# A change to a kernel

A Trainium2 kernel in raw Bass. Each change is traced through the code before it is run; then its result is given, and at the end why.

## The inputs

From the reference program:

~~~python
kernel_name = 'mk_macaron_d1_jaxref_r8_5dbe2b'
~~~

The reference program's inputs, by name, type and shape:

~~~text
L0_attn_hidden_tokens: float32 [8, 512, 128]
L0_attn_W_in: float32 [128, 644]
L0_attn_conv_w: float32 [384, 4]
L0_attn_conv_b: float32 [384]
L0_attn_dt_bias: float32 [4]
L0_attn_A_log: float32 [4]
L0_attn_D_param: float32 [4]
L0_attn_norm_w: float32 [256]
L0_attn_W_out: float32 [256, 128]
L0_attn_rms_w: float32 [128]
L0_attn_mlp_w1: float32 [128, 512]
L0_attn_mlp_b1: float32 [512]
L0_attn_mlp_w2: float32 [512, 128]
L0_attn_mlp_b2: float32 [128]
L0_ffn_ln1_w: float32 [128]
L0_ffn_ln1_b: float32 [128]
L0_ffn_ln2_w: float32 [128]
L0_ffn_ln2_b: float32 [128]
L0_ffn_conv_w: float32 [128, 1, 3]
L0_ffn_attn_w: float32 [128, 384]
L0_ffn_proj_w: float32 [128, 128]
L0_ffn_router_w: float32 [128, 4]
L0_ffn_expert_wv: float32 [4, 128, 1024]
L0_ffn_expert_proj: float32 [4, 512, 128]
~~~

## The kernel

This version passes the check below. Parts that the changes do not touch are left out, as marked.

~~~python
import concourse.bass as bass
from concourse import mybir
from contextlib import ExitStack
F32 = mybir.dt.float32
BF16 = mybir.dt.bfloat16
I32 = mybir.dt.int32
ALU = mybir.AluOpType
ACT = mybir.ActivationFunctionType
AX_X = mybir.AxisListType.X
P = 128
EPS = 1e-5
HEADS, HD = 16, 8
GROUP = 4
GROUPS = HEADS // GROUP
HALF = 64
# ... lines 16 to 18 left out
K_ROWS = ((2, 3, 4), (1, 5), (0,))
MROW = 6 * HD
SHIFTS = 2
KROW = MROW + SHIFTS
STACK_DMAS = 24
# ... lines 24 to 29 stand in the diff
MLP = 512
ATANH_TERMS = 8
PACK = {}
# ... lines 33 to 39 stand in the diff
NO_FILL = ("stats", "norm", "high", "mid", "low", "pv_last", "e_stats", "e_norm", "store", "gather", "combine", "load",
           "conv", "step_size", "BC", "xs", "mh_var", "mh_norm")
FRONT = [("stats",), ("norm",), ("hT",), ("qk", 0), ("qk", 1), ("v",), ("high",), ("mid",), ("low",)]
# ... lines 43 to 53 left out
def expert_steps():
    steps = [("hb", 0)]
    for u in range(UNITS):
        steps += [("gate", u), ("value", u)]
        if u == 0:
# ... lines 59 to 67 stand in the diff
             ("z", 1), ("conv", 1), ("step_size",), ("BC",), ("sums",), ("xs", 0), ("xs", 1), ("xsT", 0), ("xsT", 1), ("BT",), ("G",)]
            + [("decay", j) for j in range(4)] + [("state", j) for j in range(3)] + [("head_decay", j) for j in range(1, 4)]
            + [("Y0",), ("Y1",)]
            + [("sumsq",), ("out",), ("mh_var",), ("mh_norm",), ("hT",)] + [("up", c) for c in range(4)]
            + [("mlp",), ("back",)])
# ... lines 73 to 79 stand in the diff
    if half == 0:
        return row if row < LAG else 2 * row - LAG
    return 2 * row + LAG + 1 if row < rows - LAG else rows + row
def turn(i, rows):
    def steps(stage, row, half=0, first=0, last=None):
        at = ffn(half, row, rows) if stage != "M" else row
        here = 0 <= row < rows
        return [(stage, at, row, half, step) if here else None for step in STEPS[stage][first:last]]
    return [steps("F", i - LAG, 1) + steps("F", i + 1),
            steps("C", i) + steps("C", i - LAG, 1),
            steps("B", i - LAG - 1, 1) + steps("B", i),
            steps("M", i - 1, first=M_CUT) + steps("M", i, last=M_CUT),
            steps("E", i - LAG - 1, 1) + steps("E", i),
# ... lines 93 to 108 stand in the diff
def fills(order):
    pieces, whole, count = {}, {}, [0, 0]
    for _, stage, at, _, _, step in order:
        mine = whole.setdefault((stage, at), {}) if stage in "EM" else pieces.setdefault(at, {})
        if step[0] not in NO_FILL:
# ... lines 114 to 118 left out
    for lane, stage, at, row, half, _ in order:
# ... lines 120 to 122 left out
    assert all(next(stage, None) is None for stage in running.values())
XROWS = 5
def build_program(nc, A):
    NB, T, C = A["x"].shape
    NT = T // P
# ... lines 128 to 133 stand in the diff
        def sb(name, shape, dt=F32):
            return ctx.enter_context(nc.sbuf_tensor(name, shape, dt))
# ... lines 136 to 140 left out
        ident = sb("ident", [P, P])
        identb = sb("identb", [P, P], BF16)
        upto = sb("upto", [P, P])
        after = sb("after", [P, P])
        ones = sb("ones", [P, P])
        spots = sb("spots", [P, 4, P], BF16)
        ramps = sb("ramps", [P, 2, HALF], BF16)
        cosT = sb("cosT", [P, 512])
        sinT = sb("sinT", [P, 512])
# ... lines 150 to 156 stand in the diff
        w1 = sb("w1", [P, MLP])
        w2 = sb("w2", [P, 4, P])
        negA = sb("negA", [P, MH])
        tie = sb("tie", [P, EXPERTS])
# ... lines 161 to 163 left out
        before = sb("before", [P, EXPERTS, EXPERTS, 4])
# ... lines 165 to 167 left out
        def v(name, k=0, n=1):
            a = PACK[name][0] + k
            return vec[:, a:a + n]
        X = [sb(f"x{k}", [P, 4, P]) for k in range(XROWS)]
# ... lines 172 to 184 left out
        high = [sb(f"high{k}", [P, T], BF16) for k in range(2)]
        midl = [sb(f"mid{k}", [P, T], BF16) for k in range(2)]
        low = [sb(f"low{k}", [P, T], BF16) for k in range(2)]
        stk = [[sb(f"stq{k}", [P, 8, T], BF16), sb(f"stk{k}", [P, 8, T], BF16)] for k in range(2)]
# ... lines 189 to 195 left out
        yT = sb("yT", [P, T])
        u1 = [sb(f"u1_{k}", [P, 4, P]) for k in range(2)]
# ... lines 198 to 201 left out
        e_hn = u
# ... lines 203 to 207 left out
        tiles_before = sb("tiles_before", [P, EXPERTS, EXPERTS, 4])
        base = sb("base", [P, EXPERTS])
        place = sb("place", [P, 4, EXPERTS])
        passed = sb("passed", [P, UNITS, EXPERTS - 1])
# ... lines 212 to 222 stand in the diff
        m_pw = sb("m_pw", [P, 4])
        m_r = sb("m_r", [P, 4])
        mu = sb("mu", [P, 4, P])
        uT = sb("uT", [P, T])
# ... lines 227 to 232 left out
        BT = sb("BT", [NS, T])
# ... lines 234 to 254 left out
        ga = [scratch[:, T * k:T * (k + 1)] for k in range(4)]
        gb, gt = ([conv[:, q + k] for k in range(2)] for q in (0, 2))
# ... lines 257 to 273 stand in the diff
        block = ctx.enter_context(nc.Block())
        def used(eng, freed, steps, fill):
            for slot in range(len(freed)):
                counts = [t // len(freed) + 2 for t in steps if t % len(freed) == slot]
# ... lines 278 to 283 left out
        def w_used(eng, *steps, fill=None):
            used(eng, w_freed, steps, fill)
# ... lines 286 to 292 left out
        def row_ready(eng, row, half):
            if half:
                eng.wait_ge(s["m_x"], row + 1)
            else:
                eng.wait_ge(s["x_loaded"], 16 * (row + 1))
# ... lines 298 to 307 left out
                return [(k - 2, 1, 0, 384), (k - 2, 3, 384, 128)]
            return [(q, 2, 256 * q, 256) for q in range(2)]
# ... lines 310 to 323 stand in the diff
                def stack(side, piece, product):
                    for a in range(2):
                        first = HALF * a + HD * product
                        sp.dma_start(stk[n % 2][side][first:first + HD, :, :],
                                     piece[side][HALF * a:HALF * a + HALF, :]).then_inc(s["a_stacked"], 16)
                for task in FRONT:
                    kind = task[0]
                    if kind == "high" and n >= 2:
                        sp.wait_ge(s["a_filled"], a_fill[n - 2]["exp", GROUPS - 1, TILES - 1] + 1)
# ... lines 333 to 342 stand in the diff
                    if task[0] == "shift":
                        g = task[1]
                        sp.wait_ge(s["a_shiftT"], n * GROUPS + g + 1)
                        for piece in range(SHIFTS):
                            sp.dma_start(stk[n % 2][0][MROW + piece:P:HALF, 2 * g:2 * g + 2, :],
                                         shiftT[GROUP * piece:GROUP * (piece + 1), :]).then_inc(s["a_shifted"], 16)
# ... lines 349 to 355 left out
            def loads_of(n, row, half):
                sp.wait_ge(s["e_scattered"], 64 * (n + 1))
                if n > 0:
                    sp.wait_ge(s["w_filled"], w_fill["E", n - 1]["value", UNITS - 1] + 1)
                sp.dma_start(hb[:], hd[n % 2].rearrange("(u p) c -> p u c", p=P)).then_inc(s["e_loaded"], 16)
                yield
            def gather(n, row, half):
                tiles = od[n % 2].rearrange("(u p) c -> p u c", p=P)
                if n >= 2:
                    sp.wait_ge(s["e_gathered"], 64 * (n - 1))
                for k, (first, last) in enumerate(((0, PART), (PART, UNITS))):
                    w_used(sp, w_fill["E", n]["down", last - 1])
                    sp.dma_start(tiles[:, first:last], ob[:, first:last]).then_inc(s["e_stored"], 16)
                    yield
                yield
                if half:
                    sp.wait_ge(s["e_x"], n + 1)
                    sp.dma_start(out_v[row:row + 1].rearrange("b p j c -> p (b j) c"),
                                 X[row % XROWS][:]).then_inc(s["out_stored"], 16)
                    if row + XROWS < NB:
                        sp.wait_ge(s["out_stored"], 16 * (row + 1))
                        sp.wait_ge(s["x_loaded"], 16 * (row + XROWS))
                        load(row + XROWS)
                yield
            def mamba(i, row, half):
# ... lines 381 to 386 stand in the diff
                sp.dma_start(dst[:], src).then_inc(s["weights_loaded"], 16)
# ... lines 388 to 396 stand in the diff
        def _(pe):
            def transpose4(dst, src, ind):
                for j in range(4):
                    last = pe.transpose(dst(j), src(j), ind)
                return last
            def front(n, row, half):
                for task in FRONT:
# ... lines 404 to 408 left out
                    if kind == "qk":
                        ring, _, _ = p_slot(t)
                        p_used(pe, fill=t)
                    else:
                        flat, _, _ = w_slot(t)
# ... lines 414 to 417 left out
                    elif kind == "qk":
                        side = task[1]
# ... lines 420 to 431 left out
            def core(n, row, half):
# ... lines 433 to 444 left out
                def masked(ring, by_key, blocks, diagonal):
                    at = [2 * diagonal(c, w) // P for _, _, c, w in blocks]
                    for part in range(2):
                        for a in range(2):
                            rows = slice(HALF * a, HALF * a + HALF)
                            bank = ring[:, a, :].rearrange("p (b w) -> p b w", w=HALF)
                            dst = (bank[:, at[0] + part, :] if len(at) == 1 else
# ... lines 452 to 456 left out
                for task in CORE:
# ... lines 458 to 463 left out
                    if paired(task):
                        ring, _, _ = p_slot(t)
                        p_used(pe, fill=t)
                    else:
                        flat, _, _ = w_slot(t)
                        w_used(pe, fill=t)
                    if kind == "max":
                        _, g, k = task
# ... lines 472 to 474 left out
                        for q, j, c, w in max_blocks(k):
                            for a in range(2):
                                rows = slice(HALF * a, HALF * a + MROW)
                                last = pe.matmul(ring[:, a, c:c + w], stq[rows, 2 * g + q, j * P:(j + 1) * P],
                                                 stk_[rows, 2 * g + q, 0:w], start=False, stop=True, skip_group_check=True)
                    elif kind == "shift":
                        g = task[1]
                        pe.wait_ge(s["a_shift"], n * GROUPS + g + 1)
                        dst = flat[0:GROUP * SHIFTS, 0:T // 2].bitcast(BF16)
                        last = transpose4(lambda j: dst[:, j * P:(j + 1) * P], lambda j: shift[:, j, :], identb[:])
                    elif kind == "exp":
                        _, g, k = task
# ... lines 487 to 489 left out
                        for q, kb, c, w in exp_blocks(k):
                            for a in range(2):
                                rows = slice(HALF * a, HALF * a + KROW)
# ... lines 493 to 504 left out
            def back(n, row, half):
                for task in BACK:
# ... lines 507 to 511 left out
                    flat, _, _ = w_slot(t)
                    reads = {("yT",): [("back", GROUPS - 1)], ("proj",): [("yT",)], ("logits",): [("e_hT",)]}.get(task, [])
# ... lines 514 to 540 left out
                    last.then_inc(s["w_filled"], 1)
# ... lines 542 to 547 left out
            def experts(n, row, half):
# ... lines 549 to 551 left out
                expert = []
                for task in EXPERT:
                    t = step.get(task)
                    kind, u = task
                    ring, _, _ = w_slot(t)
# ... lines 557 to 566 stand in the diff
                            pe.wait_ge(s["e_tile"], n + 1)
                            pe.reg_load(numbers, tile_e[n % 2][0:1, :])
                            expert = [pe.snap(number, min_val=0, max_val=EXPERTS - 1) for number in numbers]
                            pe.wait_ge(s["e_loaded"], 16 * (n + 1))
                        for k, tile in enumerate(range(PART * u, min(PART * (u + 1), UNITS))):
# ... lines 572 to 583 stand in the diff
            def mamba(i, row, half):
                step = w_fill["M", i]
                def chunk(ring, w, src, n0, m=P):
                    return pe.matmul(ring, w[:, n0:n0 + m], src[:], start=True, stop=True)
# ... lines 588 to 597 left out
                for task in MAMBA:
# ... lines 599 to 603 left out
                    ring, _, _ = w_slot(t)
                    reads = {"xbc": [step["uT",]], "up": [step["hT",]]}.get(kind, [])
                    if task == ("state", 0):
                        reads = [step["BT",]]
                    elif kind == "Y0":
                        reads = [step["xsT", 0], step["xsT", 1]] + [step["state", j] for j in range(3)]
                    elif kind == "back":
                        reads = [step["mlp",]]
# ... lines 612 to 684 left out
                    last.then_inc(s["w_filled"], 1)
                    yield
            numbers = [pe.alloc_register(f"expert{u}") for u in range(UNITS)]
            pe.wait_ge(s["const_loaded"], 16 * len(loads))
            pe.wait_ge(s["setup_dve2"], 1)
            schedule(order, {"F": front, "C": core, "B": back, "E": experts, "M": mamba, "G": gather, "L": loads_of})
        @block.scalar
# ... lines 692 to 697 stand in the diff
                    if kind == "hT":
                        t = a_fill[n][task]
                        flat, freed, filled = w_slot(t)
                        act.wait_ge(s["w_filled"], filled)
                        act.activation(hT[:, 2:], flat[:], ACT.Identity, scale=v("ln1_w"), bias=v("ln1_b")).then_inc(freed, 1)
                    elif kind == "high":
                        if n > 0:
                            act.wait_ge(s["a_stacked"], n * STACK_DMAS * 16)
# ... lines 706 to 715 stand in the diff
                    act.wait_ge(s["a_pv"], (n * GROUPS + g + 1) * len(PRODUCTS))
                    if g > 0:
# ... lines 718 to 720 left out
                    copy(osb[:], obank[:]).then_inc(s["a_osb"], 1)
                for task in CORE:
                    kind = task[0]
                    if kind in ("shift", "exp"):
                        ring, freed, filled = (p_slot if kind == "exp" else w_slot)(a_fill[n][task])
                        act.wait_ge(s["a_filled" if kind == "exp" else "w_filled"], filled)
                    if kind == "shift":
                        copy(shiftT[:], ring[0:GROUP * SHIFTS, 0:T // 2].bitcast(BF16)).then_inc(s["a_shiftT"], 1)
                        act.wait_ge(s["a_shiftT"], n * GROUPS + task[1] + 1)
                        act.sem_inc(freed, 1)
                    elif kind == "exp":
                        _, g, k = task
# ... lines 733 to 741 left out
            def back(n, row, half):
                for task in BACK:
# ... lines 744 to 749 left out
                    elif kind == "e_hT":
                        act.activation(e_hT[:], flat[:], ACT.Identity, scale=v("ln2_w"), bias=v("ln2_b")).then_inc(freed, 1)
# ... lines 752 to 757 left out
            def experts(n, row, half):
                step = w_fill["E", n]
                for task in EXPERT:
                    t = step.get(task)
                    kind, u = task
                    if t is not None and kind != "value":
                        ring, freed, filled = w_slot(t)
                        act.wait_ge(s["w_filled"], filled)
                    if kind == "hb":
                        first, last = PART * u, min(PART * (u + 1), UNITS)
# ... lines 768 to 778 stand in the diff
                        copy(ob[:, u, :], ring[:, 0:P]).then_inc(freed, 1)
                    yield
            def mamba(i, row, half):
                step = w_fill["M", i]
                for task in MAMBA:
# ... lines 784 to 787 left out
                    if kind in ("uT", "xbc", "z", "sums", "BT", "decay", "head_decay", "hT", "up", "mlp"):
                        act.wait_ge(s["w_filled"], filled)
                    if kind == "uT":
                        copy(uT[:], ring[:]).then_inc(freed, 1)
# ... lines 792 to 847 left out
        def _(pool):
# ... lines 849 to 857 left out
            def core(n, row, half):
                src, mv, rstd = X[row % XROWS], a_mv[n % 2], a_r[n % 2]
# ... lines 860 to 871 left out
            def back(n, row, half):
                for task in BACK:
                    if task[0] == "e_stats":
                        rsqrt(e_r, e_pw, s["e_var"], n + 1, s["e_rstd"])
                    elif task[0] == "rank":
                        pool.wait_ge(s["e_slot"], n + 1)
                        if n >= 2:
                            pool.wait_ge(s["e_loaded"], 16 * (n - 1))
                        else:
                            pool.wait_ge(s["e_zeroed"], 32)
                        for j in range(4):
                            pool.indirect_dma_start(hd[n % 2], bass.IndirectOffsetOnAxis(slot[n % 2][:, j:j + 1], 0),
                                                    e_hn[:, j, :], None).then_inc(s["e_scattered"], 16)
                    yield
            def gather(n, row, half):
                for task in GATHER:
                    if task[0] == "gather":
                        pool.wait_ge(s["e_stored"], 32 * (n + 1))
                        if n > 0:
                            pool.wait_ge(s["e_x"], n)
                        for j in range(4):
                            pool.indirect_dma_start(got[:, j, :], None, od[n % 2],
                                                    bass.IndirectOffsetOnAxis(slot[n % 2][:, j:j + 1], 0)).then_inc(s["e_gathered"], 16)
                    yield
# ... lines 896 to 902 stand in the diff
                for task in MAMBA:
                    t = step.get(task)
# ... lines 905 to 932 left out
                    elif kind == "mh_var":
                        rsqrt(m_r, m_pw, s["m_var3"], i + 1, s["m_rstd3"])
                        pool.tensor_tensor(tmp[:], mh[:], x1[:], ALU.add).then_inc(s["m_tmp"], 1)
# ... lines 936 to 938 left out
            for e in range(EXPERTS):
                pool.memset(tie[:, e:e + 1], float(EXPERTS - e)).then_inc(s["setup_pool"], 1)
# ... lines 941 to 943 left out
            pool.memset(vx[0][:, :, :, HD:HD + 1], 1.0).then_inc(s["setup_pool"], 1)
            pool.memset(vx[1][:, :, :, HD:HD + 1], 1.0).then_inc(s["setup_pool"], 1)
            pool.memset(hb[:].rearrange("p u c -> p (u c)"), 0.0).then_inc(s["setup_pool"], 1)
            pool.memset(before[:].rearrange("p e f k -> p (e f k)"), 0.0).then_inc(s["setup_pool"], 1)
            pool.wait_ge(s["setup_pool"], 14)
            for e in range(1, EXPERTS):
# ... lines 950 to 955 stand in the diff
            def linker(sem, per, n):
                count = [0]
                def link(ins):
                    count[0] += 1
                    ins.then_inc(sem, 1)
                    dve.wait_ge(sem, n * per + count[0])
# ... lines 962 to 970 left out
            def front(n, row, half):
                link, count = linker(s["a_link"], F_LINKS, n)
                src, mv, rstd = X[row % XROWS], a_mv[n % 2], a_r[n % 2]
# ... lines 974 to 989 left out
                for task in FRONT[2:]:
# ... lines 991 to 1005 left out
                    elif kind == "qk":
                        side = task[1]
# ... lines 1008 to 1027 left out
                            dve.tensor_tensor(low[side][:], rqk[side], midl[side][:], ALU.subtract).then_inc(s["a_low"], 1)
# ... lines 1029 to 1037 left out
            def core(n, row, half):
                link, count = linker(s["c_link"], C_LINKS, n)
                for task in CORE:
# ... lines 1041 to 1048 left out
                    if kind == "max":
                        _, g, k = task
# ... lines 1051 to 1075 left out
            def back(n, row, half):
                link, count = linker(s["b_link"], B_LINKS, n)
                for task in BACK:
# ... lines 1079 to 1093 left out
                        dve.tensor_scalar(e_pw[:], e_mv[:, :, 1], EPS, None, ALU.add).then_inc(s["e_var"], 1)
                    elif kind == "e_norm":
                        dve.wait_ge(s["e_rstd"], n + 1)
# ... lines 1097 to 1099 left out
                        last.then_inc(s["e_hn"], 1)
                    elif kind == "logits":
# ... lines 1102 to 1107 left out
                        dve.tensor_tensor(pick[:], lsel[:], lmax[:].unsqueeze(2).to_broadcast([P, 4, EXPERTS]),
                                          ALU.is_equal).then_inc(s["e_pick"], 1)
                    elif kind == "rank":
                        dve.wait_ge(s["setup_rank"], EXPERTS - 1 + UNITS)
                        if n >= 2:
                            dve.wait_ge(s["e_gathered"], 64 * (n - 1))
                            dve.wait_ge(s["w_filled"], w_fill["E", n - 2]["value", UNITS - 1] + 1)
                        total = flat[:, 0:EXPERTS]
                        rank = flat[:, EXPERTS:5 * EXPERTS].rearrange("p (j e) -> p j e", e=EXPERTS)
                        link(dve.tensor_tensor(filled_tiles[:], total.unsqueeze(2).to_broadcast([P, EXPERTS, 4]),
                                               starts[:, 0:4].unsqueeze(1).to_broadcast([P, EXPERTS, 4]), ALU.is_gt))
                        link(dve.tensor_tensor(tiles_before[:].rearrange("p e f k -> p e (f k)"),
                                               filled_tiles[:].rearrange("p f k -> p (f k)").unsqueeze(1).to_broadcast([P, EXPERTS, 4 * EXPERTS]),
# ... lines 1121 to 1125 left out
                        link(dve.tensor_reduce(lmax[:], place[:], AX_X, ALU.add))
                        dve.tensor_copy(slot[n % 2][:], lmax[:]).then_inc(s["e_slot"], 1)
# ... lines 1128 to 1133 stand in the diff
            def loads_of(n, row, half):
                yield
            def gather(n, row, half):
                link, count = linker(s["g_link"], G_LINKS, n)
                x = X[row % XROWS][:].rearrange("p j c -> p (j c)")
# ... lines 1139 to 1145 stand in the diff
                        assert count[0] == G_LINKS, count
                    yield
            def experts(n, row, half):
                step = w_fill["E", n]
                if n == 0:
                    weights()
                for task in EXPERT:
                    kind, u = task
# ... lines 1154 to 1160 stand in the diff
                        w_used(dve, step["gate", u])
                        dve.wait_ge(s["w_filled"], filled)
                        dve.tensor_tensor(y_u, y_u, ring[:], ALU.mult).then_inc(freed, 1)
                    yield
            def mamba(i, row, half):
                step, x1 = w_fill["M", i], X[row % XROWS]
                link, count = linker(s["m_link"], M_LINKS, i)
                dve.wait_ge(s["e_x"], ffn(0, i, NB) + 1)
                statistics(link, x1, m_st, m_mv)
                dve.tensor_scalar(m_pw[:], m_mv[:, :, 1], EPS, None, ALU.add).then_inc(s["m_var"], 1)
# ... lines 1171 to 1299 left out
            sc = 0
            def step(ins):
                nonlocal sc
                sc += 1
                ins.then_inc(s["setup_chain"], 1)
            dve.wait_ge(s["const_loaded"], 16 * len(loads))
            dve.tensor_scalar(negA[:], v("A_log", 0, MH), 88.0, None, ALU.min).then_inc(s["setup_dve"], 1)
# ... lines 1307 to 1310 left out
            step(dve.tensor_copy(spots[:].rearrange("p k c -> p (k c)"), scratch[:, 0:4 * P]))
            step(dve.tensor_copy(ramps[:].rearrange("p k c -> p (k c)"), scratch[:, 4 * P:5 * P]))
# ... lines 1313 to 1322 stand in the diff
            dve.wait_ge(s["setup_pool"], 14)
# ... lines 1324 to 1331 stand in the diff
                    step(dve.tensor_scalar(W_out[:, c, :], W_out[:, c, :], v("norm_w", c), None, ALU.mult))
                dve.wait_ge(s["setup_chain"], sc)
                dve.sem_inc(s["setup_weights"], 1)
            schedule(order, {"F": front, "C": core, "B": back, "E": experts, "M": mamba, "G": gather, "L": loads_of})
_WEIGHTS = {"attn_w": "L0_ffn_attn_w", "proj_w": "L0_ffn_proj_w", "wv": "L0_ffn_expert_wv", "ep": "L0_ffn_expert_proj",
            "W_in": "L0_attn_W_in", "W_out": "L0_attn_W_out", "w1": "L0_attn_mlp_w1", "w2": "L0_attn_mlp_w2"}
def packed_vectors(inputs):
# ... lines 1339 to 1341 left out
    def rows(a):
        return np.broadcast_to(a[None, :], (P, a.shape[0]))
    cols = {
# ... lines 1345 to 1348 left out
        "mconv_b": get("L0_attn_conv_b").reshape(3, P).T,
        "dt_bias": rows(get("L0_attn_dt_bias")), "A_log": rows(get("L0_attn_A_log")),
# ... lines 1351 to 1356 stand in the diff
    import numpy as np
    a, d, hp = np.meshgrid(np.arange(2), np.arange(HD), np.arange(HEADS // 2), indexing="ij")
    head = GROUP * (hp // 2) + 2 * a + hp % 2
    return a.reshape(-1), head.reshape(-1), d.reshape(-1)
def attention_weights(w):
    import numpy as np
    _, head, d = channel_order()
    plain, turned = head * HD + d, head * HD + (d + HD // 2) % HD
    return np.concatenate([w[:, plain], w[:, turned], w[:, P + plain], w[:, P + turned], w[:, 2 * P:]], axis=1)
def shape_constants(T):
# ... lines 1367 to 1369 left out
    after = (r[:, None] > r[None, :]).astype(np.float32)
# ... lines 1371 to 1374 left out
    _, _, d = channel_order()
    cos = np.cos(ang).astype(np.float32).T[d]
    sin = (np.sin(ang) * sign).astype(np.float32).T[d]
    row, col = (r % HALF)[:, None], r[None, :]
# ... lines 1379 to 1383 left out
    return np.ascontiguousarray(np.concatenate([np.eye(P, dtype=np.float32), upto, after, cos, sin] + masks, axis=1))
def kernel(**inputs):
# ... lines 1386 to 1393 left out
    A = {k: nc.dram_tensor(f"in_{k}", a.shape, F32, kind="ExternalInput").ap() for k, a in host.items()}
    A["out"] = nc.dram_tensor("out_x", x.shape, F32, kind="ExternalOutput").ap()
# ... lines 1396 to 1398 left out
~~~

## The check

Each version is built for the chip and then run in the instruction-level simulator with its race detector on. The run must end, and the outputs must be finite and agree with the reference within bounds. A version can fail by a data race, a semaphore race, a deadlock, NaN or inf, wrong values, a read of memory that it has not written, or a refusal by the build. The simulator fills memory that was never written with NaN and refuses most reads of bytes that still belong to an earlier tile.

## Change 1, to the kernel above

~~~diff
--- before.py
+++ after.py
@@ -24,6 +24,8 @@
 NEG = -1e30
 EXPERTS, DFF = 4, 512
 UNITS = 7
+YV = 3
+WEIGHTS = 4
 PART = 4
 MH, MP, NS, TAPS = 4, 64, 64, 4
 DIN = MH * MP
@@ -33,7 +35,7 @@
 _at = 0
 for _name, _w in (("ln1_w", 1), ("ln1_b", 1), ("ln2_w", 1), ("ln2_b", 1), ("aconv", 3), ("router", EXPERTS),
                   ("mconv", 3 * TAPS), ("mconv_b", 3), ("dt_bias", MH), ("A_log", MH), ("D", 2),
-                  ("norm_w", 2), ("rms_w", 1), ("b1", 4), ("b2", 1)):
+                  ("norm_w", 2), ("rms_w", 1), ("b1", 4), ("b2", 1), ("lane", 1)):
     PACK[_name] = (_at, _w)
     _at += _w
 PACKED = _at
@@ -59,9 +61,7 @@
             steps.append(("hb", 1))
         if u >= 2:
             steps.append(("down", u - 2))
-        if u >= 1:
-            steps.append(("yT", u - 1))
-    return steps + [("down", UNITS - 2), ("yT", UNITS - 1), ("down", UNITS - 1)]
+    return steps + [("down", UNITS - 2), ("down", UNITS - 1)]
 GATHER = [("store", 0), ("store", 1), ("gather",), ("combine",)]
 def mamba_steps():
     return ([("stats",), ("norm",), ("uT",), ("xbc", 2), ("xbc", 0), ("dt",), ("conv", 2), ("xbc", 1), ("z", 0), ("conv", 0),
@@ -73,7 +73,7 @@
 PAIRS, SINGLES = 2, 3
 CORE, EXPERT, MAMBA = core_steps(), expert_steps(), mamba_steps()
 STEPS = {"F": FRONT, "C": CORE, "B": BACK, "E": EXPERT, "M": MAMBA, "G": GATHER, "L": [("load",)]}
-F_LINKS, C_LINKS, B_LINKS, G_LINKS, M_LINKS = 8, 7, 15, 1, 27
+F_LINKS, C_LINKS, B_LINKS, G_LINKS, M_LINKS = 8, 7, 16, 1, 27
 M_CUT = 10
 LAG = 2
 def ffn(half, row, rows):
@@ -93,16 +93,29 @@
             steps("G", i - LAG - 1, 1) + steps("G", i),
             steps("L", i - LAG - 1, 1) + steps("L", i)]
 ORDER = (
-    "13213211321312312131231123132103113103113013163101313011314031414314031431401431431401431431431414314314143143"
-    "14314143143144441241524141241210215121215012151016110114414014414140144141441041441410541441414041414144141441"
-    "415115115131331333133313"
+    "00000000011111111111111111111111111111111111111111111111122220222020604404444044404444054440444444455533333333"
+    "33131311313131131311313131131311313131131311313113131311313113131311313113131311313122220222020604404444044404"
+    "44405444044444445553333333333131311313131131311313103113103113013131013130113103113103131013131013131311313113"
+    "13131131311212112121021121210121101611011414014414140141414104141414051414140414141414141415115115131331333133"
+    "31313213211321312312131231123132103113103113013163101313011314031413410314314013413410134134143114314314131431"
+    "43141314314441214521412412102151212150121510161101141401441414014141410414141405141414041414141414141511511513"
+    "13313331333131321321132131231213123112313210311310311301316310131301131403141341031431401341341013413414311431"
+    "43141314314314131431444121452141241210215121215012151016110114140144141401414141041414140514141404141414141414"
+    "15115115131331333133313132132113213123121312311231321031131031130131631013130113140314134103143140134134101341"
+    "34143114314314131431431413143144412145214124121021512121501215101611011414014414140141414104141414051414140414"
+    "14141414141511511513133133313331313213211321312312131231123132103113103113013163101313011314031413410314314013"
+    "41341013413414311431431413143143141314314441214521412412102151212150121510161101141401441414014141410414141405"
+    "14141404141414141414151151151313313331333131321321132131231213123112313210311310311301316310131301131403141341"
+    "03143140134134101341341431143143141314314314131431444121452141241212151212151215116111141414414141414141414141"
+    "45141414414141414141415115115131331333133313323232323232323320330330363033034034340343403434034344343434343434"
+    "34344411451414111511151151111111111111111111111111111111111112222222200060040440440440444444444444411451414111"
+    "51115115111111111111111111111111111111111111222222226444444444444444444444544555"
 )
 def plan(rows):
-    out = []
-    for i in range(-1, rows + LAG + 1):
-        lanes = [iter(lane) for lane in turn(i, rows)]
-        out += [(lane, *step) for lane in map(int, ORDER) if (step := next(lanes[lane])) is not None]
-        assert all(next(lane, None) is None for lane in lanes)
+    turns = [turn(i, rows) for i in range(-1, rows + LAG + 1)]
+    lanes = [iter([step for steps in turns for step in steps[lane] if step is not None]) for lane in range(len(turns[0]))]
+    out = [(lane, *next(lanes[lane])) for lane in map(int, ORDER)]
+    assert all(next(lane, None) is None for lane in lanes)
     return out
 def paired(task):
     return task[0] in ("qk", "max", "exp")
@@ -128,6 +141,7 @@
     assert C == P and NT == 4
     x_v = A["x"].rearrange("b (j p) c -> b p j c", p=P)
     out_v = A["out"].rearrange("b (j p) c -> b p j c", p=P)
+    wv_rows = A["wv"].rearrange("e c n -> (e c) n")
     hd = [nc.dram_tensor(f"hd{k}", [UNITS * P, C], F32, kind="Internal").ap() for k in range(2)]
     od = [nc.dram_tensor(f"od{k}", [UNITS * P, C], F32, kind="Internal").ap() for k in range(2)]
     with ExitStack() as ctx:
@@ -150,7 +164,7 @@
         vec = sb("vec", [P, PACKED])
         attn_w = sb("attn_w", [P, 5 * P])
         proj_w = sb("proj_w", [P, P])
-        wv = sb("wv", [P, EXPERTS, 2 * DFF])
+        wv = [sb(f"wv{k}", [P, 2 * DFF]) for k in range(WEIGHTS)]
         ep = sb("ep", [P, EXPERTS, 4, P])
         W_in = sb("W_in", [P, 2 * DIN + 2 * NS + MH])
         W_out = sb("W_out", [P, 2, P])
@@ -212,11 +226,12 @@
         tile_at = sb("tile_at", [P, UNITS])
         slot = [sb(f"slot{k}", [P, 4], I32) for k in range(2)]
         tile_e = [sb(f"tile_e{k}", [P, UNITS], I32) for k in range(2)]
+        row_at = sb("row_at", [P, UNITS])
+        w_row = [sb(f"w_row{k}", [P, UNITS], I32) for k in range(2)]
         hb = sb("hb", [P, UNITS, P])
         got = sb("got", [P, 4, P])
         hTd = hb[:].rearrange("p u c -> p (u c)")
-        yv = [sb(f"yv{k}", [P, T]) for k in range(2)]
-        yaT = [sb(f"yaT{k}", [P, T]) for k in range(2)]
+        yv = [sb(f"yv{k}", [P, T]) for k in range(YV)]
         ob = sb("ob", [P, UNITS, P])
         m_st = sb("m_st", [P, 4, 6])
         m_mv = sb("m_mv", [P, 4, 2])
@@ -257,17 +272,18 @@
         mlT = zs[1]
         names = """
             setup_chain const_loaded attn_w_loaded weights_loaded setup_weights setup_pool
-            setup_dve setup_act setup_dve2 setup_rank x_loaded out_stored a_link c_link b_link
+            setup_dve setup_ones setup_act setup_dve2 setup_rank x_loaded out_stored a_link c_link b_link
             a_mid_copied a_u a_var a_rstd a_hn a_cT a_rope a_high a_mid a_low a_stacked a_shift a_shiftT
             a_shifted a_pv a_osb a_filled a_freed0 a_freed1 g_link
-            e_var e_rstd e_hn e_pick e_slot e_tile e_zeroed e_scattered e_loaded e_tanh
-            e_stored e_gathered e_x w_filled w_freed0 w_freed1 w_freed2
+            e_var e_rstd e_hn e_pick e_slot e_tile e_row e_zeroed e_scattered e_loaded e_tanh
+            e_stored e_gathered e_x e_weights0 e_weights1 e_weights2 e_weights3 w_filled w_freed0 w_freed1 w_freed2
             m_link m_var m_rstd m_u m_conv m_ctanh m_xs m_BC m_ztanh m_dtexpin m_dtexp m_a m_MV
             m_Xw m_Lg m_Ce m_yd m_gT m_gq m_var2 m_rstd2 m_mh m_ssq m_var3 m_rstd3 m_hn
             m_gtanh m_ga m_tmp m_x
         """.split()
         s = {n: ctx.enter_context(nc.semaphore(n)) for n in names}
         a_freed = [s[f"a_freed{k}"] for k in range(PAIRS)]
+        e_weights = [s[f"e_weights{k}"] for k in range(WEIGHTS)]
         w_freed = [s[f"w_freed{k}"] for k in range(SINGLES)]
         order = plan(NB)
         a_fill, w_fill = fills(order)
@@ -310,14 +326,11 @@
         loads = [(ident, A["consts"][:, 0:P]), (upto, A["consts"][:, P:2 * P]), (after, A["consts"][:, 2 * P:3 * P]),
                  (cosT, A["consts"][:, 3 * P:3 * P + 512]), (sinT, A["consts"][:, 3 * P + 512:3 * P + 1024]),
                  (vec, A["packed"]), (scratch[:, 0:5 * P], A["consts"][:, 3 * P + 1024:])]
-        wloads = [(wv, A["wv"].rearrange("e c n -> c e n")),
-                  (ep, A["ep"].rearrange("e (k f) c -> f e k c", f=P)), (W_in, A["W_in"]),
+        wloads = [(ep, A["ep"].rearrange("e (k f) c -> f e k c", f=P)), (W_in, A["W_in"]),
                   (W_out, A["W_out"].rearrange("(k f) c -> f k c", f=P)), (w1, A["w1"]),
                   (w2, A["w2"].rearrange("(k f) c -> f k c", f=P))]
         @block.sync
         def _(sp):
-            for dst, src in loads:
-                sp.dma_start(dst[:], src).then_inc(s["const_loaded"], 16)
             def load(row):
                 sp.dma_start(X[row % XROWS][:], x_v[row:row + 1].rearrange("b p j c -> p (b j) c")).then_inc(s["x_loaded"], 16)
             def front(n, row, half):
@@ -333,10 +346,14 @@
                     if kind in ("high", "mid", "low"):
                         piece, ready, which = {"high": (high, s["a_high"], 0), "mid": (midl, s["a_mid_copied"], 1),
                                                "low": (low, s["a_low"], 2)}[kind]
-                        for side in range(2):
+                        for side in range(2 if n > 0 else 1):
                             sp.wait_ge(ready, 2 * n + side + 1)
                             for product in (Q_ROWS, K_ROWS)[side][which]:
                                 stack(side, piece, product)
+                    if kind == "low" and n == 0:
+                        for later in range(2, XROWS):
+                            sp.wait_ge(s["x_loaded"], 16 * later)
+                            load(later)
                     yield
             def core(n, row, half):
                 for task in CORE:
@@ -381,6 +398,8 @@
                 for _ in MAMBA:
                     yield
             load(0)
+            for dst, src in loads:
+                sp.dma_start(dst[:], src).then_inc(s["const_loaded"], 16)
             sp.dma_start(attn_w[:], A["attn_w"]).then_inc(s["attn_w_loaded"], 16)
             sp.dma_start(proj_w[:], A["proj_w"]).then_inc(s["attn_w_loaded"], 16)
             for dst, src in wloads:
@@ -388,9 +407,9 @@
             sp.wait_ge(s["setup_pool"], 14)
             for k in range(2):
                 sp.dma_start(hd[k].rearrange("(u p) c -> p u c", p=P), hb[:]).then_inc(s["e_zeroed"], 16)
-            for row in range(1, XROWS):
-                sp.wait_ge(s["x_loaded"], 16 * row)
-                load(row)
+            sp.wait_ge(s["x_loaded"], 16)
+            load(1)
+            sp.wait_ge(s["setup_ones"], 2)
             schedule(order, {"F": front, "C": core, "B": back, "E": experts, "M": mamba, "G": gather, "L": loads_of})
             sp.wait_ge(s["out_stored"], 16 * NB)
         @block.tensor
@@ -557,10 +576,8 @@
                     reads = []
                     if kind == "gate" and u in (0, PART):
                         reads = [step["hb", u // PART]]
-                    elif kind == "yT":
+                    elif kind == "down":
                         reads = [step["value", u]]
-                    elif kind == "down":
-                        reads = [step["yT", u]]
                     w_used(pe, *reads, fill=t)
                     if kind == "hb":
                         if u == 0:
@@ -572,12 +589,15 @@
                             last = pe.transpose(ring[:, k * P:(k + 1) * P], hb[:, tile, :], ident[:])
                     elif kind in ("gate", "value"):
                         o = DFF if kind == "value" else 0
-                        last = pe.matmul(ring[:], hTd[:, u * P:(u + 1) * P], wv[:, expert[u], o:o + DFF], start=True, stop=True)
-                    elif kind == "yT":
-                        last = transpose4(lambda j: ring[:, j * P:(j + 1) * P], lambda j: yv[u % 2][:, j * P:(j + 1) * P], ident[:])
+                        weights = wv[(n * UNITS + u) % WEIGHTS]
+                        if kind == "gate":
+                            pe.wait_ge(e_weights[(n * UNITS + u) % WEIGHTS], 16 * ((n * UNITS + u) // WEIGHTS + 1))
+                        for c in range(DFF // P):
+                            last = pe.matmul(ring[:, c * P:(c + 1) * P], weights[:, o + c * P:o + (c + 1) * P],
+                                             hTd[:, u * P:(u + 1) * P], start=True, stop=True)
                     elif kind == "down":
                         for k in range(4):
-                            last = pe.matmul(ring[:, 0:P], yaT[u % 2][:, k * P:(k + 1) * P], ep[:, expert[u], k, :],
+                            last = pe.matmul(ring[:, 0:P], yv[u % YV][:, k * P:(k + 1) * P], ep[:, expert[u], k, :],
                                              start=(k == 0), stop=(k == 3))
                     last.then_inc(s["w_filled"], 1)
                     yield
@@ -692,6 +712,12 @@
         def _(act):
             def copy(dst, src):
                 return act.activation(dst, src, ACT.Copy)
+            def stack_keys(piece, which):
+                for product in K_ROWS[which]:
+                    for a in range(2):
+                        first = HALF * a + HD * product
+                        act.dma_start(stk[0][1][first:first + HD, :, :],
+                                      piece[1][HALF * a:HALF * a + HALF, :]).then_inc(s["a_stacked"], 16)
             def front(n, row, half):
                 for task in FRONT:
                     kind = task[0]
@@ -706,10 +732,20 @@
                         for side in range(2):
                             act.wait_ge(s["a_rope"], 2 * n + side + 1)
                             copy(high[side][:], rqk[side]).then_inc(s["a_high"], 1)
+                        if n == 0:
+                            act.wait_ge(s["setup_ones"], 2)
+                            act.wait_ge(s["a_high"], 2)
+                            stack_keys(high, 0)
                     elif kind == "mid":
                         for side in range(2):
                             act.wait_ge(s["a_mid"], 2 * n + side + 1)
                             copy(midl[side][:], rqk[side]).then_inc(s["a_mid_copied"], 1)
+                        if n == 0:
+                            act.wait_ge(s["a_mid_copied"], 2)
+                            stack_keys(midl, 1)
+                    elif kind == "low" and n == 0:
+                        act.wait_ge(s["a_low"], 2)
+                        stack_keys(low, 2)
                     yield
             def core(n, row, half):
                 def copy_out(g):
@@ -768,11 +804,9 @@
                         act.activation(hTd[:, first * P:last * P], ring[:, 0:(last - first) * P], ACT.Identity,
                                        scale=v("ln2_w"), bias=v("ln2_b")).then_inc(freed, 1)
                     elif kind == "gate":
-                        if u >= 2:
-                            w_used(act, step["yT", u - 2])
-                        act.activation(yv[u % 2][:], ring[:], ACT.Tanh).then_inc(s["e_tanh"], 1)
-                    elif kind == "yT":
-                        copy(yaT[u % 2][:], ring[:]).then_inc(freed, 1)
+                        if u >= YV:
+                            act.wait_ge(s["w_filled"], step["down", u - YV] + 1)
+                        act.activation(yv[u % YV][:], ring[:], ACT.Tanh, scale=0.5).then_inc(s["e_tanh"], 1)
                     elif kind == "down":
                         if n > 0 and u == 0:
                             act.wait_ge(s["e_stored"], 32 * n)
@@ -896,7 +930,19 @@
             def loads_of(n, row, half):
                 yield
             def experts(n, row, half):
-                for _ in EXPERT:
+                def fetch(u):
+                    m = n * UNITS + u
+                    if m >= WEIGHTS:
+                        pool.wait_ge(s["w_filled"], w_fill["E", (m - WEIGHTS) // UNITS]["value", (m - WEIGHTS) % UNITS] + 1)
+                    pool.indirect_dma_start(wv[m % WEIGHTS][:], None, wv_rows,
+                                            bass.IndirectOffsetOnAxis(w_row[n % 2][:, u:u + 1], 0)).then_inc(e_weights[m % WEIGHTS], 16)
+                for kind, u in EXPERT:
+                    if (kind, u) == ("hb", 0):
+                        pool.wait_ge(s["e_row"], n + 1)
+                        for first in range(WEIGHTS - 1):
+                            fetch(first)
+                    elif kind == "value" and u + WEIGHTS - 1 < UNITS:
+                        fetch(u + WEIGHTS - 1)
                     yield
             def mamba(i, row, half):
                 step, x1 = w_fill["M", i], X[row % XROWS]
@@ -950,6 +996,9 @@
                 pool.memset(before[:, e, 0:e, :].rearrange("p f k -> p (f k)"), float(P)).then_inc(s["setup_rank"], 1)
             for k in range(UNITS):
                 pool.memset(starts[:, k:k + 1], float(k * P)).then_inc(s["setup_rank"], 1)
+            pool.wait_ge(s["setup_rank"], EXPERTS - 1 + UNITS)
+            for k in range(2):
+                pool.memset(stk[k][1][:].rearrange("p h t -> p (h t)"), 1.0).then_inc(s["setup_ones"], 1)
             schedule(order, {"F": front, "C": core, "B": back, "E": experts, "M": mamba, "G": gather, "L": loads_of})
         @block.vector
         def _(dve):
@@ -1128,6 +1177,8 @@
                         link(dve.tensor_tensor(passed[:], starts[:].unsqueeze(2).to_broadcast([P, UNITS, EXPERTS - 1]),
                                                base[:, 1:EXPERTS].unsqueeze(1).to_broadcast([P, UNITS, EXPERTS - 1]), ALU.is_ge))
                         link(dve.tensor_reduce(tile_at[:], passed[:], AX_X, ALU.add))
+                        link(dve.tensor_scalar(row_at[:], tile_at[:], float(P), v("lane"), ALU.mult, ALU.add))
+                        dve.tensor_copy(w_row[n % 2][:], row_at[:]).then_inc(s["e_row"], 1)
                         dve.tensor_copy(tile_e[n % 2][:], tile_at[:]).then_inc(s["e_tile"], 1)
                         assert count[0] == B_LINKS, count
                     yield
@@ -1139,7 +1190,9 @@
                 for task in GATHER:
                     if task[0] == "combine":
                         dve.wait_ge(s["e_gathered"], 64 * (n + 1))
-                        link(dve.tensor_tensor(got[:], got[:], u1[n % 2][:], ALU.add))
+                        flat_got, flat_u1 = (a[:].rearrange("p j c -> p (j c)") for a in (got, u1[n % 2]))
+                        link(dve.scalar_tensor_tensor(out=flat_got, in0=flat_got, scalar=0.5, in1=flat_u1, op0=ALU.mult,
+                                                      op1=ALU.add))
                         dve.scalar_tensor_tensor(out=x, in0=got[:].rearrange("p j c -> p (j c)"), scalar=0.5, in1=x, op0=ALU.mult,
                                                  op1=ALU.add).then_inc(s["e_x"], 1)
                         dve.wait_ge(s["e_x"], n + 1)
@@ -1154,7 +1207,7 @@
                     if kind == "value":
                         ring, freed, filled = w_slot(step[task])
                         gate_ring, gate_freed, _ = w_slot(step["gate", u])
-                        y_u = yv[u % 2][:]
+                        y_u = yv[u % YV][:]
                         dve.wait_ge(s["e_tanh"], n * UNITS + u + 1)
                         dve.scalar_tensor_tensor(out=y_u, in0=y_u, scalar=1.0, in1=gate_ring[:], op0=ALU.add,
                                                  op1=ALU.mult).then_inc(gate_freed, 1)
@@ -1313,10 +1366,6 @@
             step(dve.tensor_scalar(v("mconv", 0, 12), v("mconv", 0, 12), 0.5, None, ALU.mult))
             step(dve.tensor_scalar(v("mconv_b", 0, 3), v("mconv_b", 0, 3), 0.5, None, ALU.mult))
             step(dve.tensor_scalar(v("b1", 0, 4), v("b1", 0, 4), 0.5, None, ALU.mult))
-            dve.wait_ge(s["setup_chain"], sc)
-            for a in range(2):
-                for k in range(2):
-                    step(dve.memset(stk[k][1][HALF * a + 32:HALF * (a + 1)], 1.0))
             dve.wait_ge(s["setup_act"], 1)
             step(dve.tensor_scalar(negA[:], negA[:], -1.0, None, ALU.mult))
             dve.wait_ge(s["setup_chain"], sc)
@@ -1324,8 +1373,6 @@
             dve.sem_inc(s["setup_dve2"], 1)
             def weights():
                 dve.wait_ge(s["weights_loaded"], 16 * len(wloads))
-                for e in range(EXPERTS):
-                    step(dve.tensor_scalar(wv[:, e, 0:DFF], wv[:, e, 0:DFF], 0.5, None, ALU.mult))
                 step(dve.tensor_scalar(W_in[:, 0:DIN], W_in[:, 0:DIN], 0.5, None, ALU.mult))
                 step(dve.tensor_scalar(w1[:], w1[:], v("rms_w"), 0.5, ALU.mult, ALU.mult))
                 for c in range(2):
@@ -1351,6 +1398,7 @@
         "D": np.repeat(get("L0_attn_D_param"), MP).reshape(2, P).T,
         "norm_w": get("L0_attn_norm_w").reshape(2, P).T, "rms_w": get("L0_attn_rms_w")[:, None],
         "b1": get("L0_attn_mlp_b1").reshape(4, P).T, "b2": get("L0_attn_mlp_b2")[:, None],
+        "lane": np.arange(P, dtype=np.float32)[:, None],
     }
     return np.ascontiguousarray(np.concatenate([cols[name] for name in PACK], axis=1))
 def channel_order():
~~~

### Trace

1. Hunks in order.
 - Constants: `YV = 3`, `WEIGHTS = 4`. Pack gains `("lane", 1)`.
 - `expert_steps`: the `yT` steps go. `B_LINKS` 15 to 16.
 - `ORDER`/`plan`: one string over all turns, each lane flattened.
 - `wv_rows` DRAM view. `wv` becomes four [128, 1024] tiles. New `row_at`, `w_row[2]`. `yv` has three slots, `yaT` goes.
 - Semaphores: `setup_ones`, `e_row`, `e_weights0..3`.
 - SP: `wv` leaves `wloads`, `load(0)` comes first, loads 2..4 move into front 0, and keys of n = 0 are stacked by ACT.
 - PE: gate/value matmuls have swapped operands, `down` reads `yv`.
 - ACT: tanh with `scale=0.5`, `stack_keys`.
 - Pool: `fetch`, memset of `stk[k][1]`.
 - DVE: `row_at`, `w_row`, combine with 0.5, setup memsets and `wv` scaling removed.

2. Space. `wv` was 4*1024*4 = 16384 bytes per partition and is four times 4096 now. `yv` adds 2048, `yaT` returns 4096. `row_at` and `w_row` add about 84 bytes. The total falls.

3. Expert arithmetic. PE writes `ring[:, c*P:(c+1)*P]` from stationary `weights[:, o+cP...]` and moving `hTd[:, u*P...]`: feature by token, four chunks. Each has `start=True` in one bank. The Trainium skill says `first_mm` clears bits and not data; no chunk is accumulated onto, so chunk 0 survives. `down` takes `yv[:, k*P...]` (features k*128+p by token) against `ep[:, expert, k, :]`, loaded by `"e (k f) c -> f e k c"`. Features match and the output is token by channel, as `ob` expects.
 Scale: previously the gate was halved in `wv`, giving silu(g)*value. Now (tanh(g/2)+1)*g*value is twice that. `combine` computes 0.5*got + u1, then x += 0.5*that. The factor 2 is undone and u1 is unscaled. Values agree.

4. Is `yv` overwritten early? At u = 3 ACT waits `w_filled >= step["down", 0] + 1`; `down 0` is emitted at u = 2, before gate 3. At u = 6 it waits for down 3, emitted at u = 5. For u = 0..2 of the next n there is no explicit wait, but ACT's own previous step `("down", 6)` waited on its `filled`, and PE fills rise in order, so downs 4, 5 and 6 have read slots 1, 2, 0. On the read side, `down` waits through `w_used` on `value u`, whose `freed` is incremented by the DVE multiply that finishes `y_u`. Removing `yaT` leaves no reader. Closed.

5. Weight fetches. At `hb 0` Pool waits `e_row >= n+1` and fetches 0, 1, 2; at value u = 0..3 it fetches 3..6. All seven are covered, each before its gate. With n = 0, m = 4: issued at value 1, waits for value 0's `w_filled`, slot 0. n = 1, u = 0: m = 7, slot 3, waits for unit 3 of n = 0. Last unit of n = 1: m = 13, slot 1, waits for m = 9, unit 2 of n = 1. PE gate m waits `16 * (m // 4 + 1)`: m = 0 gives 16, m = 4 gives 32, m = 7 gives 32 on semaphore 3.
 Could two DMAs share a semaphore in flight? Fetch m+4 follows value m, which follows gate m's wait for the full count. One per semaphore, as the skill's DMA page on semaphores asks.

6. Indices. `tile_at` counts three comparisons, so it is 0..3; `row_at` = tile*128 + lane is at most 511, inside 4*128 rows. `lane` is packed last under the same name and arrives with `vec`. `row_at` is linked before `tensor_copy(w_row)`; b links rise by one, matching 16. `w_row[n%2]` rewritten at n+2: DVE `rank` waits `w_filled` for `("value", 6)` of n, after PE met all seven `e_weights` waits, so no index read is pending. `row_at` is read by DVE only, and DVE's link waits before its next linked write (`tile_at`'s is the last) cover that read. The index AP has the same form as `slot`'s.

7. The ones rows. Pool writes all of `stk[k][1]` with 1.0, then SP waits `setup_ones >= 2` before `schedule`, and ACT waits it before `stack_keys`. Rows 48 and 49 of each half stay ones, rows 0..47 are overwritten by DMA. PE's order against the memset runs through `a_stacked`. Pool's preceding waits are on its own `setup_pool` and `setup_rank`, so no cycle with SP.

8. `a_stacked` now has two issuers. SP gives 2*6 = 12 DMAs, ACT 12, total 24 = `STACK_DMAS`. Can n = 1 increments meet a wait meant for n = 0? SP's n = 1 high stack needs `a_high >= 3`, and ACT increments that only after `a_stacked >= 384`. So n = 0 is complete first. ACT waits its own `a_high >= 2` and `a_mid_copied >= 2` and DVE's `a_low >= 2` before each issue. Closed.

9. Loads. x(1) waits 16; front 0's `low` step waits 32, 48, 64 for rows 2, 3, 4. Later `load(row + XROWS)` waits `16*(row+5)`. Each load follows completion of the former, so `row_ready` counts identify rows. Front 0 needs row 0 and the ones memset but none of rows 2 to 4, so the delay makes no cycle. `hd` zeroing still precedes the `hb` load through `e_zeroed` and `e_scattered`.

10. Removed setup lines. The `setup_chain` wait that left with the memsets guarded nothing for `negA`, which has `setup_act`; the next wait on `sc` follows. `weights()` waits 16*5 by `len(wloads)`, and its remaining operands are still loaded.

11. `ORDER`. Is any step placed before one it needs? The opening reads nine 0s, then a run of 1s, then 2s, a 6, 4s and 5s with F of the next row between, then 3s: F0, C0, B0, load, E0, G0, M0, the dependency order. The final turns end with the 4s and then 5s. A wrong digit count would raise on `next` or on the assertion. All engines share one order, so waits point backward if the string is topological. The full string cannot be executed here, and some guards of buffers shared between F, C and B are left out. The printed guards are indexed by n, by row or by fill rather than by turn, so they move with the order.

12. Weighing. The riskiest new access is the indirect fetch into `wv[m % 4]` while PE may still read it; `pool.wait_ge(s["w_filled"], ... ["value", ...] + 1)` closes it, and the gate wait closes the read. The remaining doubt is the long schedule string, a possible deadlock. No fault was found in the printed lines, so the forecast is that it passes.

Verdict before the run: it passes the check (chance of passing: 82 in 100).

### Result

The version passed the check.

## Why change 1 passed

A near version failed with a semaphore race:

~~~text
SemaphoreRace: PE (I-1455) waits for semaphore $143 e_weights >= 16, which can be met by Pool (I-18430) (incremented it to 16) and also by Pool (I-18439) (incremented it to 64): on hardware the wait may pass after either.
~~~

From that version to this one:

~~~diff
--- before.py
+++ after.py
@@ -276,6 +276,6 @@
             a_mid_copied a_u a_var a_rstd a_hn a_cT a_rope a_high a_mid a_low a_stacked a_shift a_shiftT
             a_shifted a_pv a_osb a_filled a_freed0 a_freed1 g_link
-            e_var e_rstd e_hn e_pick e_slot e_tile e_row e_weights e_zeroed e_scattered e_loaded e_tanh
-            e_stored e_gathered e_x w_filled w_freed0 w_freed1 w_freed2
+            e_var e_rstd e_hn e_pick e_slot e_tile e_row e_zeroed e_scattered e_loaded e_tanh
+            e_stored e_gathered e_x e_weights0 e_weights1 e_weights2 e_weights3 w_filled w_freed0 w_freed1 w_freed2
             m_link m_var m_rstd m_u m_conv m_ctanh m_xs m_BC m_ztanh m_dtexpin m_dtexp m_a m_MV
             m_Xw m_Lg m_Ce m_yd m_gT m_gq m_var2 m_rstd2 m_mh m_ssq m_var3 m_rstd3 m_hn
@@ -284,4 +284,5 @@
         s = {n: ctx.enter_context(nc.semaphore(n)) for n in names}
         a_freed = [s[f"a_freed{k}"] for k in range(PAIRS)]
+        e_weights = [s[f"e_weights{k}"] for k in range(WEIGHTS)]
         w_freed = [s[f"w_freed{k}"] for k in range(SINGLES)]
         order = plan(NB)
@@ -591,5 +592,5 @@
                         weights = wv[(n * UNITS + u) % WEIGHTS]
                         if kind == "gate":
-                            pe.wait_ge(s["e_weights"], 16 * (n * UNITS + u + 1))
+                            pe.wait_ge(e_weights[(n * UNITS + u) % WEIGHTS], 16 * ((n * UNITS + u) // WEIGHTS + 1))
                         for c in range(DFF // P):
                             last = pe.matmul(ring[:, c * P:(c + 1) * P], weights[:, o + c * P:o + (c + 1) * P],
@@ -935,5 +936,5 @@
                         pool.wait_ge(s["w_filled"], w_fill["E", (m - WEIGHTS) // UNITS]["value", (m - WEIGHTS) % UNITS] + 1)
                     pool.indirect_dma_start(wv[m % WEIGHTS][:], None, wv_rows,
-                                            bass.IndirectOffsetOnAxis(w_row[n % 2][:, u:u + 1], 0)).then_inc(s["e_weights"], 16)
+                                            bass.IndirectOffsetOnAxis(w_row[n % 2][:, u:u + 1], 0)).then_inc(e_weights[m % WEIGHTS], 16)
                 for kind, u in EXPERT:
                     if (kind, u) == ("hb", 0):
@@ -1161,5 +1162,4 @@
                             dve.wait_ge(s["e_gathered"], 64 * (n - 1))
                             dve.wait_ge(s["w_filled"], w_fill["E", n - 2]["value", UNITS - 1] + 1)
-                            dve.wait_ge(s["e_weights"], 16 * UNITS * (n - 1))
                         total = flat[:, 0:EXPERTS]
                         rank = flat[:, EXPERTS:5 * EXPERTS].rearrange("p (j e) -> p j e", e=EXPERTS)
~~~

The easiest place to break was the completion count of the weight fetches. At `("hb", 0)` of n = 0 Pool issues three of them with `fetch(first)` and no wait between them, and the fourth follows at value 0.

The near version gave all of them one semaphore, `e_weights`, and PE waited for 16, 32, 48 and so on. Its message says that the wait for 16 can be met by I-18430, which brings it to 16, and also by I-18439, which brings it to 64. Likely these are the first and fourth fetches.

The rule is in the message and in the Trainium skill's page on DMA: a DMA's engines finish independently, so increments of later DMAs can fill an earlier one's count. PE could then read `wv[0]` before it has landed.

The passing version increments `e_weights[m % WEIGHTS]` and waits there for `16 * ((n * UNITS + u) // WEIGHTS + 1)`. Slot 0 gets m = 0, then m = 4. Fetch 4 is held by `pool.wait_ge(s["w_filled"], ...)` for value 0. PE issues value 0 only after gate 0's wait, so only one fetch per semaphore is in flight. The same wait keeps fetch 4 from overwriting `wv[0]` while PE reads it.

On a chip. No chip run of this version is shown, and a pass in the simulator leaves that open.

The trace in hindsight. The forecast was right. Step 5 decided it: "One per semaphore" is the property that the near version lacked, and its numbers recount correctly (m = 0 gives 16, m = 4 gives 32, m = 7 gives 32 on the fourth semaphore).

Step 8's 12 DMAs from SP rest on `Q_ROWS`, which is left out, though `STACK_DMAS = 24` less ACT's 12 agrees. Step 11 read only the ends of the schedule string and left the shared-buffer guards of F, C and B open. The result settles that doubt for the simulator: no deadlock and no race. Step 12 ranked as riskiest the overwrite of `wv`; the near version failed on the count of the fetch itself, which step 5 had closed.

To carry over. When a change keeps several DMAs in flight and a consumer waits for each by count, check that each slot has its own semaphore and that the next DMA on it is issued only after the consumer's wait for the previous one has passed or after the previous one has completed.
